# A change to a kernel

A Trainium2 kernel in raw Bass. Each change is traced through the code before it is run; then its result is given, and at the end why.

## The inputs

From the reference program:

~~~python
kernel_name = 'mk_seq_preln_d1_jaxref_r4_7b5705'
_drawn_inputs = setup_inputs
def setup_inputs(seed: int=0):
    np.random.seed(seed)
    _w = jnp.asarray
    def _L0_attn_setup():
        import jax, jax.numpy as jnp
        import numpy as np
        D_MODEL = 512
        N_HEADS = 32
        N_KV_HEADS = 8
        D_K = D_MODEL // N_HEADS
        REPS = N_HEADS // N_KV_HEADS
        B, S = (2, 512)
        key = jax.random.key(seed)
        ks = jax.random.split(key, 6)
        sd = 1.0 / np.sqrt(D_MODEL)
        return {'x': jax.random.normal(ks[0], (B, S, D_MODEL), jnp.float32), 'Wq': jax.random.normal(ks[1], (D_MODEL, N_HEADS * D_K), jnp.float32) * sd, 'bq': jnp.zeros((N_HEADS * D_K,), jnp.float32), 'Wk': jax.random.normal(ks[2], (D_MODEL, N_KV_HEADS * D_K), jnp.float32) * sd, 'bk': jnp.zeros((N_KV_HEADS * D_K,), jnp.float32), 'Wv': jax.random.normal(ks[3], (D_MODEL, N_KV_HEADS * D_K), jnp.float32) * sd, 'bv': jnp.zeros((N_KV_HEADS * D_K,), jnp.float32), 'Wo': jax.random.normal(ks[4], (N_HEADS * D_K, D_MODEL), jnp.float32) * sd, 'bo': jnp.zeros((D_MODEL,), jnp.float32)}
    _L0_attn_in = _L0_attn_setup()
    def _L0_ffn_setup():
        import jax, jax.numpy as jnp
        import numpy as np
        NUM_EXPERTS_PER_TOK = 2
        key = jax.random.key(seed)
        k1, k2, k3, k4 = jax.random.split(key, 4)
        B, S, D, O, E = (4, 512, 512, 512, 8)
        x = jax.random.normal(k1, (B, S, D), dtype=jnp.float32)
        gate_w = jax.random.normal(k2, (E, D), dtype=jnp.float32) * (1.0 / np.sqrt(D))
        expert_w = jax.random.normal(k3, (E, O, D), dtype=jnp.float32) * (1.0 / np.sqrt(D))
        expert_b = jax.random.normal(k4, (E, O), dtype=jnp.float32) * 0.01
        return {'x': x, 'gate_w': gate_w, 'expert_w': expert_w, 'expert_b': expert_b}
    _L0_ffn_in = _L0_ffn_setup()
    _d = {'L0_attn_x': _L0_attn_in['x'], 'L0_attn_Wq': _L0_attn_in['Wq'], 'L0_attn_bq': _L0_attn_in['bq'], 'L0_attn_Wk': _L0_attn_in['Wk'], 'L0_attn_bk': _L0_attn_in['bk'], 'L0_attn_Wv': _L0_attn_in['Wv'], 'L0_attn_bv': _L0_attn_in['bv'], 'L0_attn_Wo': _L0_attn_in['Wo'], 'L0_attn_bo': _L0_attn_in['bo'], 'L0_ffn_gate_w': _L0_ffn_in['gate_w'], 'L0_ffn_expert_w': _L0_ffn_in['expert_w'], 'L0_ffn_expert_b': _L0_ffn_in['expert_b']}
    _x0 = _d['L0_attn_x']
    _d['L0_attn_x'] = jax.random.normal(jax.random.fold_in(jax.random.key(seed), 1), (1, 2048, 512), dtype=_x0.dtype)
    del _x0
    return _d
def setup_inputs(seed=0):
    import zlib
    import numpy as np
    out = dict(_drawn_inputs(seed))
    spreads = {'L0_attn_bq': (0.0, 0.312),
     'L0_attn_bk': (0.0, 0.8),
     'L0_attn_bv': (0.0, 0.1),
     'L0_attn_bo': (0.0, 0.1)}
    factors = {'L0_ffn_expert_b': 8.0}
    for name, (base, spread) in spreads.items():
        noise = np.random.default_rng([zlib.crc32(name.encode()), seed]).standard_normal(out[name].shape)
        drawn = base * np.exp(spread * noise) if base else spread * noise
        out[name] = jnp.asarray(drawn.astype(out[name].dtype))
    for name, factor in factors.items():
        out[name] = (out[name] * factor).astype(out[name].dtype)
    return out
~~~

## The kernel

This version passes the check below. Parts that the changes do not touch are left out, as marked.

~~~python
from contextlib import ExitStack
import concourse.bass as bass
from concourse import mybir
ALU = mybir.AluOpType
ACT = mybir.ActivationFunctionType
AX = mybir.AxisListType
F32 = mybir.dt.float32
BF16 = mybir.dt.bfloat16
U32 = mybir.dt.uint32
F32R = mybir.dt.float32r
P = 128
EPS = 1e-5
def preln_attention_moe(nc, x, Wq, bq, Wk, bk, Wv, bv, Wo, bo, gate_w, expert_w, expert_b, out):
# ... lines 14 to 17 left out
    G = KVD // DK
    REP = D // KVD
    KD = D // P
    CH = 512
    NC = T // CH
    TT = CH // P
    NKT = T // P
    NKC = T // CH
    N = G * NC
# ... lines 27 to 38 left out
    BEHIND = 2
# ... lines 40 to 46 left out
    def maximum_of(i, kt):
        return (i + 1, AHEAD + 2 * kt) if kt < SPLIT else (i + 2, 2 * (kt - SPLIT))
# ... lines 49 to 73 left out
    sums_rec = nc.dram_tensor("sums_rec", [REP, CH], F32).ap()
# ... lines 75 to 77 left out
    with ExitStack() as ctx:
        def sb(name, shape, dt=F32):
            return ctx.enter_context(nc.sbuf_tensor(name, shape, dt))
# ... lines 81 to 86 left out
        def sem(name):
            return ctx.enter_context(nc.semaphore(name))
        bank = ctx.enter_context(nc.psum_tensor("bank", [P, 8, CH], F32))
# ... lines 90 to 101 left out
        before = sb("before", [P, P])
# ... lines 103 to 121 left out
        o_acc = sb("o_acc", [P, CH])
        sums = sb("sums", [P, CH // 32])
        rec_b = sb("rec_b", [P, CH])
# ... lines 125 to 146 left out
        (o_hl,), = in_turn([("o_hl", [P, 2, CH], F32R)])
        scratch_sb = sb("scratch", [P, CH])
# ... lines 149 to 161 left out
        (xT, parts, qf), = in_turn(
            [("xT", [P, NC, KD, CH], F32), ("parts", [P, 5, 2, CH], F32R), ("qf", [P, 5, CH], F32)])
# ... lines 164 to 171 left out
        (_, x_all), (_, q_st, arena_p, k_st, v_all) = in_turn(
            [("x_gap", [P, NKT * (W - D)], F32),
             ("x_all", [P, NKT, D], F32)],
            [("q_gap", [P, NKT * (W - D)], F32),
             ("q_st", [P, SLOTS, REP, CH], F32R),
# ... lines 177 to 181 left out
        (_, at_hi2, at_lo2, at_hi0, at_lo0, at_hi1, at_lo1), (we_hi, x2T_hi, x2T_lo), (_, wo_t, _) = in_turn(
            [("we_hi_early", [P, EA, KD, D], F32R), ("at_hi2", [P, KD, CH], F32R), ("at_lo2", [P, KD, CH], F32R),
             ("at_hi0", [P, KD, CH], F32R), ("at_lo0", [P, KD, CH], F32R), ("at_hi1", [P, KD, CH], F32R),
             ("at_lo1", [P, KD, CH], F32R)],
            [("we_hi", [P, E, KD, D], F32R), ("x2T_hi", [P, 2, KD, P], F32R), ("x2T_lo", [P, 2, KD, P], F32R)],
            [("we_hi_seven", [P, E - 1, KD, D], F32R), ("wo_t", [P, KD, D], F32), ("wo_t_end", [P, KD, D], F32)])
        lgT = pad_row[:, 0:CH]
# ... lines 189 to 194 left out
        fin = [(v_flat, pad_row[:, 0:D]), (rec_b[:, :], bo_sb[:, :]), (o_acc[:, :], scratch)]
# ... lines 196 to 252 left out
        o_ready = sem("o_ready")
# ... lines 254 to 355 left out
        def _(pool):
# ... lines 357 to 383 left out
                      allow_small_or_imprecise_dtypes=True).then_inc(pool_step, 1)
            pool.wait_ge(pool_step, 13)
            pool.iota(tok_no[:, :], [[P, NKT]], base=0, channel_multiplier=1,
                      allow_small_or_imprecise_dtypes=True).then_inc(pool_step, 1)
            pool.wait_ge(pool_step, 14)
            pool.wait_ge(ident_ready, 1)
            for r in HALVES:
                for slot in range(KSLOTS):
                    pool.dma_start(k_st[r + CROW:r + ROWS, slot, :].rearrange("p (r s) -> p r s", s=P).bitcast(F32),
                                   ones[0:2, :].unsqueeze(1).to_broadcast([2, T // P, P])).then_inc(ones_ready, 16)
            pool.memset(rec_b[:, :], 1.0).then_inc(pool_step, 1)
            def place_values(g):
                pool.tensor_copy(v_cur[:, :, 0:DK], v_all[:, :, bass.ds(g * DK, DK)]).then_inc(v_ready, 1)
            for p, (c, u) in enumerate(PROJ):
                if p == EARLY + 4:
                    pool.wait_ge(parts_ready, p)
                    pool.wait_ge(v_evac, NKT // 2)
                    place_values(0)
                    pool.wait_ge(v_ready, 1)
                if p == EARLY - 1:
                    pool.dma_start(wo_raw[:, :, :], Wo.rearrange("(k p) n -> p k n", p=P)).then_inc(wo_dma, 16)
                pool.wait_ge(hi_ready, p + 1)
                pool.tensor_tensor(parts[:, u, 1, :], qf[:, u, :], parts[:, u, 0, :].bitcast(F32),
                                   ALU.subtract).then_inc(parts_ready, 1)
            pool.wait_ge(parts_stored, 16 * len(PROJ))
            pool.dma_start(bo_sb[:, :], bo.partition_broadcast(P)).then_inc(wc_dma, 16)
            pool.wait_ge(proj_full, len(PROJ))
            def load_expert(e):
                pool.dma_start(we_raw[:, bass.ds(e, 1), :, :].squeeze(1),
                               expert_w[bass.ds(e, 1)].squeeze(0).rearrange("(k p) n -> p k n", p=P)).then_inc(wc_dma, 16)
            load_expert(0)
            assert E == G
            pool.wait_ge(pool_step, 15)
            def scatter(n):
                c = n // TT
                if n == 0:
                    pool.wait_ge(fill_dma, 16 * -(-NX // FILL))
                    pool.wait_ge(tok_ready, NC - 1)
                if n % TT == 0:
                    pool.wait_ge(slots_ready, c + 1)
                    if c == NC - 1:
                        pool.wait_ge(tok_ready, NC)
                pool.wait_ge(nmr_ready, n + 1)
                for a in range(2):
                    pool.indirect_dma_start(slots_x, bass.IndirectOffsetOnAxis(ap=slot_i[:, a, n:n + 1], axis=0),
                                            x2_all[:, n, :], None).then_inc(sc_dma[c], 16)
            def shift_parts(j):
                pool.wait_ge(maxq_ready, j + 1)
                pool.tensor_scalar(negated[:, :], max_q[:, :], -1.0, None, ALU.mult).then_inc(neg_step, 1)
                pool.wait_ge(neg_step, 2 + 2 * (j - 1) + 1)
                pool.tensor_copy(parts_q[:, 0, :], negated[:, :]).then_inc(neg_step, 1)
                pool.wait_ge(neg_step, 2 + 2 * (j - 1) + 2)
                pool.tensor_tensor(parts_q[:, 1, :], negated[:, :], parts_q[:, 0, :].bitcast(F32),
# ... lines 437 to 443 stand in the diff
                                   ).then_inc(sums_dma, 16)
                pool.wait_ge(rec_ready, i)
                pool.dma_start(sums_rec.rearrange("h (a q) -> (h a) q", a=32), sums[:, :]).then_inc(rec_dma, 16)
                if i == N:
                    scatter(0)
                pool.wait_ge(rec_dma, 16 * i)
                for h in range(REP):
                    pool.dma_start(rec_b[32 * h:32 * h + DK, :], sums_rec[h].partition_broadcast(DK)).then_inc(recb_dma, 16)
                if i == N:
                    scatter(1)
                pool.wait_ge(recb_dma, 16 * REP * i)
                pool.tensor_tensor(o_acc[:, :], o_acc[:, :], rec_b[:, :], ALU.mult).then_inc(o_norm, 1)
                pool.wait_ge(o_norm, i)
                if i > 1:
                    pool.wait_ge(o_dma, 16 * REP * (i - 1))
                    pool.wait_ge(eh_dma, 16 * min(i, E * KD))
                pool.tensor_copy(o_hl[:, 0, :], o_acc[:, :]).then_inc(o_hi, 1)
                pool.wait_ge(o_hi, i)
                pool.tensor_tensor(o_hl[:, 1, :], o_acc[:, :], o_hl[:, 0, :].bitcast(F32), ALU.subtract).then_inc(o_lo, 1)
                if i < N - 1:
                    shift_parts(i + 1)
                pool.wait_ge(o_lo, 2 + i)
                for h in range(REP):
                    row = (g * REP + h) * DK
                    pool.dma_start(at_parts[:, row:row + DK, qc * CH:(qc + 1) * CH].rearrange("a d q -> d a q"),
                                   o_hl[32 * h:32 * h + DK, :, :].bitcast(F32)).then_inc(o_dma, 16)
            def split_weights(q, i):
                e, k, half = q // KD, q % KD, q % 2
                pool.wait_ge(wc_dma, 16 * (1 + e + 1))
                pool.wait_ge(o_dma, 16 * REP * i)
                pool.tensor_copy(o_hl[:, half, :], we_raw[:, e, k, :]).then_inc(eh_ready, 1)
                pool.wait_ge(eh_ready, q + 1)
                pool.tensor_tensor(we_lo[:, e, k, :], we_raw[:, e, k, :], o_hl[:, half, :].bitcast(F32),
                                   ALU.subtract).then_inc(elo_ready, 1)
                pool.dma_start(we_his[e, k], o_hl[:, half, :].bitcast(F32)).then_inc(eh_dma, 16)
            def residual(c):
                pool.wait_ge(s_full, UNITS * (N - NC + c + 1))
                pool.dma_start(x2_all[:, c * TT:(c + 1) * TT, 0:D], x_t[:, c * TT:(c + 1) * TT, :]).then_inc(xr_dma, 16)
            def add_bias_o(c):
                pool.tensor_copy(x2_all[:, c * TT:(c + 1) * TT, TOK:TOK + 1],
                                 tok_no[:, c * TT:(c + 1) * TT].unsqueeze(2)).then_inc(tok_ready, 1)
                pool.wait_ge(xr_dma, 16 * (c + 1))
                for t in range(TT):
                    tile = x2_all[:, c * TT + t, 0:D]
                    pool.tensor_tensor(tile, tile, bo_sb[:, :], ALU.add).then_inc(xb_ready, 1)
            def fill_rows(z):
                n = min(FILL, NX - z)
                if z > 0:
                    pool.wait_ge(fill_dma, 16 * (z // FILL))
                pool.dma_start(slots_x[z * P:(z + n) * P, :].rearrange("(n p) d -> p n d", p=P),
                               pad_row[:, :].unsqueeze(1).to_broadcast([P, n, W])).then_inc(fill_dma, 16)
            shift_parts(1)
            for i in range(1, N):
# ... lines 497 to 507 left out
                if i >= N - NC + 1:
                    residual(i - (N - NC) - 1)
                    add_bias_o(i - (N - NC) - 1)
            residual(NC - 1)
            divide_outputs(N)
# ... lines 513 to 529 left out
        def _(sp):
# ... lines 531 to 549 left out
            def store_parts(p):
# ... lines 551 to 553 left out
                sp.dma_start(dst[:, :, c * CH:(c + 1) * CH].rearrange("a p s -> p a s"),
# ... lines 555 to 560 left out
            def load_queries(j):
                g, qc, slot = j // NC, j % NC, j % SLOTS
                src = [q_parts[a].rearrange("(f d) s -> d f s", d=DK)[:, g * REP:(g + 1) * REP, qc * CH:(qc + 1) * CH]
# ... lines 564 to 576 left out
            def load_attention(c):
                sp.wait_ge(o_dma, 16 * REP * (N - NC + c + 1))
# ... lines 579 to 583 left out
                for a in range(2):
                    sp.dma_start(at_hl[c][a][:, :, :].bitcast(F32),
                                 at_parts[a].rearrange("(k p) t -> p k t", p=P)[:, :, c * CH:(c + 1) * CH]).then_inc(at_dma[AT_PLACE[c]], 16)
# ... lines 587 to 602 left out
            for i in range(N):
                if i < N - 1:
# ... lines 605 to 608 left out
                if i + SLOTS < N:
# ... lines 610 to 634 left out
            sp.wait_ge(pv_done, PRING // REP + NKT * N)
            load_attention(2)
            sp.wait_ge(sums_dma, 16 * REP * N)
            load_hi(0)
            sp.wait_ge(recb_dma, 16 * REP * N)
# ... lines 640 to 683 left out
            for n in range(N_NEXT, NKT):
                store_tile(n)
            sp.wait_ge(out_dma, 16 * NKT)
        @block.scalar
        def _(act):
            for s, n in ((t_evac, 2), (p_ready, 3)):
                act.sem_inc(s, n)
            act.wait_ge(consts, 1)
            act.activation(table_warm[:, 0:1], eps_sb[:, :], ACT.Sqrt)
            act.wait_ge(x_ready, 2)
            act.dma_start(wk_sb[:, :, :], Wk.rearrange("(k p) n -> p k n", p=P)).then_inc(wk_dma, 16)
            act.wait_ge(consts, 6)
            act.dma_start(wg_sb[:, :, 0:E], gate_w.rearrange("(k p) n -> p k n", p=P)).then_inc(wg_dma, 16)
            act.dma_start(wq_sb[:, :, :], Wq.rearrange("(k p) n -> p k n", p=P)).then_inc(wq_dma, 16)
            act.dma_start(bo_col[:, :], bo.rearrange("(k p) -> p k", p=P), allow_slow_non_contiguous=True).then_inc(bc_dma, 16)
            act.dma_start(wv_sb[:, :, 0:KVD], Wv.rearrange("(k p) n -> p k n", p=P)).then_inc(wv_dma, 16)
            def deviation(c):
                act.wait_ge(mv_ready, c + 1)
                act.activation(std2[:, c * TT:(c + 1) * TT], mv[:, :, 1], ACT.Sqrt, bias=eps_sb[:, 0:1]).then_inc(std_ready, 1)
            def evacuate_transposes(c):
                for t in range(TT):
                    act.wait_ge(t_full, c * TT + t + 1)
                    act.activation(xT[:, c, :, t * P:(t + 1) * P],
                                   bank[:, 6 + t % 2, :].rearrange("p (k s) -> p k s", k=KD),
                                   ACT.Copy).then_inc(t_evac, 1)
            def evacuate_projection(p):
                u = PROJ[p][1]
                act.wait_ge(proj_full, p + 1)
                bias = bk_sb[:, 0:1] if u == 0 else bq_sb[:, u - 1:u]
                act.activation(qf[:, u, :], bank[:, PROJ_BANK[p], :], ACT.Identity, bias=bias).then_inc(proj_evac, 1)
                act.wait_ge(proj_evac, p + 1)
                act.activation(parts[:, u, 0, :], qf[:, u, :], ACT.Copy).then_inc(hi_ready, 1)
            deviation(0)
            evacuate_transposes(0)
            act.wait_ge(b_dma, 32)
            deviation(1)
            for p in range(5):
                evacuate_projection(p)
            for c in range(1, NC):
                evacuate_transposes(c)
                if c < NC - 1:
                    deviation(c + 1)
                act.wait_ge(parts_stored, 16 * (4 + c))
                evacuate_projection(4 + c)
            for p in range(EARLY, LAST):
                if PROJ[p][1] == 1:
                    act.wait_ge(parts_stored, 16 * p)
                evacuate_projection(p)
                if p == EARLY + 3:
                    act.wait_ge(wo_dma, 16)
                    act.activation(wo_hi[:, :, :], wo_raw[:, :, :], ACT.Copy).then_inc(wo_split, 1)
                    act.activation(table_warm[:, 1:2], eps_sb[:, :], ACT.Exp)
# ... lines 736 to 742 stand in the diff
                    if first and u == REP + 2:
                        evacuate_projection(LAST)
                    if not first and u == REP * (BEHIND - 1) + 3:
                        copy_outputs(i)
                    act.wait_ge(s_full, UNITS * i + u + 1)
                    if u % REP == 0:
                        act.wait_ge(pv_done, NKT * i + u // REP + 1)
                    act.activation(probs[:, u % PRING, :], bank[:, ring_bank(i, ("score", u)), :],
                                   ACT.Exp, scale=SCALE).then_inc(p_ready, 1)
            for i in range(N):
                round_(i)
            copy_outputs(N)
            def hi(dst, src):
                return act.activation(dst, src, ACT.Copy)
            def logits_evac(k):
                act.wait_ge(lg_full, k + 1)
                act.activation(lgT, bank[:, LG_BANK, :], ACT.Copy).then_inc(lgT_ready, 1)
            def deviation2(n):
                act.wait_ge(var_ready, n + 1)
                act.activation(std2[:, n:n + 1], mv2[:, n, 1:2], ACT.Sqrt, bias=eps_sb[:, 0:1]).then_inc(std2_ready, 1)
            for n in range(NKT):
                if n in LOGITS_AT:
                    logits_evac(LOGITS_AT[n])
                deviation2(n)
            def transposed_hi(s):
                q, b = number(s), ring(s, 2)
                act.wait_ge(xt_full, q + 1)
                hi(x2T_hi[:, b, :, :], bank[:, XT_BANK + b, :].rearrange("p (k s) -> p k s", k=KD)).then_inc(xt_hi, 1)
            def normalise_slots(s):
                b = ring(s)
                act.wait_ge(xs_dma[b], lap(s) * 16 + 16)
                act.activation(xs[:, b, 0:D], xs[:, b, 0:D], ACT.Identity, bias=xs[:, b, NMR:NMR + 1],
                               scale=xs[:, b, RSTD:RSTD + 1]).then_inc(xsn_ready, 1)
            def difference_exp(s):
                b = ring(s)
                act.activation(gate_d[:, b, :], xs[:, b, DIFF:DIFF + 1], ACT.Exp, scale=xs[:, b, RSTD:RSTD + 1]).then_inc(diff_exp, 1)
            def output_evac(s):
                n, b = number(s), ring(s)
                act.wait_ge(y_full, n + 1)
                act.wait_ge(gate_ready, n + 1)
                if not first_pass(s):
                    act.wait_ge(y_dma[b], lap(s) * 16)
                act.activation(ys[:, b, :], bank[:, b, :], ACT.Identity, scale=gate[:, b, :]).then_inc(y_evac, 1)
            def slot_step(s):
                last = isinstance(s, int) and s >= NS - 2
                if not last and s != S1 - 2:
                    normalise_slots(later(s, 2))
                if s != NS - 1:
                    transposed_hi(later(s, 1))
                    difference_exp(later(s, 1))
                output_evac(s)
                if s == S1 - 2:
# ... lines 795 to 807 left out
        def _(pe):
            pe.wait_ge(ident_ready, 1)
            pe.wait_ge(consts, 6)
            def transpose_chunk(c):
                for t in range(TT):
                    pe.wait_ge(xn_ready, c * TT + t + 1)
                    pe.wait_ge(t_evac, c * TT + t + 1)
                    for k in range(KD):
                        mm = pe.transpose(bank[:, 6 + t % 2, k * P:(k + 1) * P], xn[:, t, k * P:(k + 1) * P], ident[:, :])
                    mm.then_inc(t_full, 1)
            def projection_step(p, k):
# ... lines 819 to 823 left out
                mm = pe.matmul(bank[:, PROJ_BANK[p], :], w, xT[:, c, k, :], start=(k == 0), stop=(k == KD - 1))
                if k == KD - 1:
                    mm.then_inc(proj_full, 1)
            for c in range(NC):
# ... lines 828 to 830 left out
                if c == 0:
                    pe.wait_ge(wg_dma, 16)
                    pe.wait_ge(pool_step, 4)
                    for k in range(KD):
                        mm = pe.matmul(bank[:, 5, 304:304 + E], ones[:, :], wg_sb[:, k, 0:E], start=(k == 0),
# ... lines 836 to 849 left out
            for k in range(KD):
                mm = pe.matmul(bank[:, 5, 304:304 + E], bo_col[:, k:k + 1].to_broadcast([P, P]), wg_sb[:, k, 0:E],
                               start=(k == 0), stop=(k == KD - 1))
            mm.then_inc(bg_full, 1)
            for b in range(NKT // 2):
# ... lines 855 to 858 left out
                for t in range(2):
                    c, q = b // 2, (b % 2 * 2 + t) * P
                    for k in range(KD):
                        mm = pe.matmul(bank[:, 4 + b % 2, t * GV:(t + 1) * GV], xT[:, c, k, q:q + P],
                                       wv_sb[:, k, :], start=(k == 0), stop=(k == KD - 1))
                mm.then_inc(v_full, 1)
            def max_half(j, m, q):
                h, qt, half = m // (2 * TT), m // 2 % TT, m % 2
# ... lines 867 to 869 left out
                return pe.matmul(bank[:, 2 + 2 * (m % 2) + q, :], q_st[r:r + CROW, j % SLOTS, h, qt * P:(qt + 1) * P],
                                 k_st[r:r + CROW, key_slot(j // NC), (2 * half + q) * CH:(2 * half + q + 1) * CH],
# ... lines 872 to 879 left out
            def score_unit(i, u):
                kt, h = u // REP, u % REP
                ring_bank_free(i, ("score", u))
                r = HALVES[h % 2]
                pe.matmul(bank[:, ring_bank(i, ("score", u)), :], k_st[r:r + ROWS, key_slot(i // NC), kt * P:(kt + 1) * P],
                          q_st[r:r + ROWS, i % SLOTS, h, :], start=True, stop=True).then_inc(s_full, 1)
            def value_product(i, kt, part):
                if part == 0:
                    pe.wait_ge(p_ready, len(SBANKS) + UNITS * i + REP * (kt + 1))
                half = slice(part * CH // 2, (part + 1) * CH // 2)
                for h in range(REP):
                    mm = pe.matmul(bank[32 * h:32 * h + 32, 6, half], v_cur[:, kt, :],
                                   probs[:, (REP * kt + h) % PRING, half],
                                   start=(kt == 0 and part == 0), stop=(kt == NKT - 1 and part == 1),
# ... lines 894 to 915 left out
            def turn_wo(j):
                if j == 0:
                    pe.wait_ge(wo_dma, 16)
                    pe.wait_ge(m_done, 2 + MUNITS * N)
                for k in range(KD):
                    mm = pe.transpose(bank[:, 2 + j, k * P:(k + 1) * P], wo_raw[:, k, j * P:(j + 1) * P], ident[:, :])
                mm.then_inc(woT_full, 1)
            def wo_gates(part):
                if part == 0:
                    pe.wait_ge(woT_evac, KD)
                    for j in range(KD):
                        mm = pe.matmul(bank[32 * j:32 * j + 32, LG_BANK, :], wg_sb[:, j, :], wo_t[:, j, :],
                                       start=True, stop=True)
                    mm.then_inc(wq_full, 1)
                else:
                    pe.wait_ge(wq_evac, 1)
                    for k in range(KD):
                        mm = pe.matmul(bank[:, RK_BANK, k * 32:(k + 1) * 32], lgT[:, k * P:(k + 1) * P], quarters[:, :],
                                       start=True, stop=True)
                    mm.then_inc(ww_full, 1)
            def gate_logits(k):
# ... lines 937 to 939 left out
                    pe.wait_ge(lgT_ready, k)
                pe.wait_ge(at_dma[AT_PLACE[k]], at_count(k))
                for part in range(2):
                    for d in range(KD):
                        mm = pe.matmul(bank[32 * d:32 * d + 32, LG_BANK, :], wowc[:, d, :],
                                       at_hl[k][part][:, d, :].bitcast(F32), start=(part == 0), stop=(part == 1),
                                       skip_group_check=True)
                mm.then_inc(lg_full, 1)
            def logits_back(k):
                pe.wait_ge(lgT_ready, k + 1)
                if k > 0:
                    pe.wait_ge(rank_read, k)
                for t in range(TT):
                    n = k * TT + t
                    mm = pe.matmul(bank[:, RK_BANK, n * E:(n + 1) * E], lgT[:, t * P:(t + 1) * P], quarters[:, 0:E],
                                   start=True, stop=True)
                mm.then_inc(gl_full, 1)
            def ranks(k):
                out_ = bank[:, RK_BANK, P + k * TT * E:P + (k + 1) * TT * E]
                pe.wait_ge(chosen_ready, k + 1)
                if k in COUNTED:
                    pe.wait_ge(sum_ready, k + 1)
                    pe.matmul(bank[:, RK_BANK, 256:256 + E], ones[:, :], chosen_sum[:, k + 1, :], start=True, stop=True)
                if k > 0:
                    pe.wait_ge(sum_ready, k)
                    pe.matmul(out_.rearrange("p (n e) -> p n e", e=E), ones[:, :],
                              chosen_sum[:, k:k + 1, :].to_broadcast([P, TT, E]), start=True, stop=False)
                pe.matmul(out_, before[:, :], chosen[:, k * TT:(k + 1) * TT, :].rearrange("p n e -> p (n e)"),
                          start=(k == 0), stop=False)
                for t in range(TT - 1):
                    mm = pe.matmul(out_[:, (t + 1) * E:TT * E].rearrange("p (n e) -> p n e", e=E), ones[:, :],
                                   chosen[:, k * TT + t:k * TT + t + 1, :].to_broadcast([P, TT - 1 - t, E]),
                                   start=False, stop=(t == TT - 2))
                mm.then_inc(rank_full, 1)
            def gates_step(what, k):
                if what == "logits":
                    gate_logits(k)
                elif what == "back":
                    logits_back(k)
                else:
                    ranks(k)
            def attention_step(i, kt):
                j, m = maximum_of(i, kt)
                with_max = j < N
                if kt == 0:
                    pe.wait_ge(shift_dma, 1 + 128 * (i + 1))
                if kt == SPLIT and with_max:
                    pe.wait_ge(q_dma, 16 * NQD * (j + 1))
                    if j % NC == 0:
                        pe.wait_ge(kr_dma, 16 * NKD * (j // NC))
                def values(part):
                    if kt >= BEHIND:
# ... lines 992 to 998 stand in the diff
                    elif kt == 0:
                        projection_step(LAST, part)
                    elif part == 0:
                        projection_step(LAST, 2)
                        projection_step(LAST, 3)
                if with_max:
                    max_unit(j, m)
                score_unit(i, REP * kt)
                score_unit(i, REP * kt + 1)
                maxima_first = i > 0 and kt == BEHIND
                if with_max and maxima_first:
                    max_unit(j, m + 1)
                values(0)
                if with_max and not maxima_first:
                    max_unit(j, m + 1)
                score_unit(i, REP * kt + 2)
                score_unit(i, REP * kt + 3)
                values(1)
                if i == N - 2 and kt in TURN_WO:
                    for j in range(2):
                        turn_wo(2 * TURN_WO.index(kt) + j)
                if i == N - 2 and kt in WO_GATES:
                    wo_gates(WO_GATES.index(kt))
                if i == N - 1 and kt in GATES:
                    gates_step(*GATES[kt])
            for i in range(N):
                for kt in range(NKT):
                    attention_step(i, kt)
            for kt in range(NKT - BEHIND, NKT):
                for part in range(2):
                    value_product(N - 1, kt, part)
            def product(out_, lhs, rhs, first=True):
                terms = [(lhs[0], rhs[0]), (lhs[1], rhs[0]), (lhs[0], rhs[1])]
                for q, (a, w) in enumerate(terms):
                    for k in range(KD):
                        mm = pe.matmul(out_, a(k), w(k), start=(first and q == 0 and k == 0),
                                       stop=(q == 2 and k == KD - 1))
                return mm
            pe.wait_ge(p_ready, len(SBANKS) + UNITS * N)
            pe.wait_ge(wlo_ready, 1)
            def attention_tile(n):
                c, q = n // TT, slice(n % TT * P, (n % TT + 1) * P)
                pe.wait_ge(at_dma[AT_PLACE[c]], at_count(c))
                if n >= len(WO_BANKS):
                    pe.wait_ge(x2_ready, n - len(WO_BANKS) + 1)
                product(bank[:, WO_BANKS[n % len(WO_BANKS)], :],
                        [lambda k: at_hl[c][0][:, k, q], lambda k: at_hl[c][1][:, k, q]],
                        [lambda k: wo_hi[:, k, :], lambda k: wo_lo[:, k, :]]).then_inc(wo_full, 1)
            for n in range(NKT):
                if n in LOGITS_AT:
                    gate_logits(LOGITS_AT[n])
                attention_tile(n)
                if n in BACK_AT:
                    logits_back(BACK_AT[n])
                if n in RANKS_AT:
                    ranks(RANKS_AT[n])
            def transpose_slots(s):
                q, b, b2 = number(s), ring(s), ring(s, 2)
                pe.wait_ge(xsn_ready, q + 1)
                pe.wait_ge(xt_evac, q + 1)
                for k in range(KD):
                    mm = pe.transpose(bank[:, XT_BANK + b2, k * P:(k + 1) * P], xs[:, b, k * P:(k + 1) * P], ident[:, :])
                mm.then_inc(xt_full, 1)
            def slot_step(s):
                n, b, b2 = number(s), ring(s), ring(s, 2)
                if s == S1:
                    pe.wait_ge(list_ready, 2)
                expert = pe.value_load(expert_i[0:1, bass.ds(n, 1)], min_val=0, max_val=E - 1)
                if s != NS - 1:
                    transpose_slots(later(s, 1))
                pe.wait_ge(xt_evac, 2 + n + 1)
                pe.wait_ge(y_evac, n + 1)
                pe.wait_ge(bias_chosen, n + 1)
                pe.matmul(bank[:, b, :], bias_row[:, b2:b2 + 1].to_broadcast([P, P]), be_hl, start=True, stop=False)
                product(bank[:, b, :], [lambda k: x2T_hi[:, b2, k, :], lambda k: x2T_lo[:, b2, k, :]],
# ... lines 1074 to 1080 stand in the diff
            pe.wait_ge(list_ready, 1)
            transpose_slots(0)
            for s in range(HEAD):
                slot_step(s)
            with pe.Fori(0, LAPS) as m:
                for j in range(UNROLL):
                    slot_step((m, j))
            for s in range(REST, NS):
                slot_step(s)
        @block.vector
        def _(dve):
            for s, n in ((pv_done, PRING // REP), (m_done, 2),
                         (shift_dma, 1), (o_lo, 2), (o_ready, 1),
                         (xt_evac, 2), (y_evac, SR)):
                dve.sem_inc(s, n)
            dve.memset(eps_sb[:, :], EPS).then_inc(consts, 1)
            dve.memset(v_cur[:, :, DK:2 * DK], 1.0).then_inc(consts, 1)
            dve.memset(pad_row[:, :], 0.0).then_inc(consts, 1)
            dve.memset(wg_sb[:, :, :], 0.0).then_inc(consts, 1)
            dve.wait_ge(consts, 4)
            dve.memset(pad_row[:, TOK:TOK + 1], NO_TOKEN).then_inc(consts, 1)
            dve.wait_ge(ident_ready, 1)
            dve.reduce_sum(quarters[:, :], ident[:, :].rearrange("p (k e) -> p e k", e=32), AX.X).then_inc(consts, 1)
            def chain(s, base):
                n = [0]
                def link(ins):
                    n[0] += 1
                    ins.then_inc(s, 1)
                    dve.wait_ge(s, base + n[0])
                    dve.sem_inc(dve_passed, 1)
                return link
            STEPS_N = TT * 2 + 1
            def normalise_chunk(c):
                link = chain(step_n, STEPS_N * c)
                for t in range(TT):
                    dve.wait_ge(x_ready, t + 1 if c == 0 else TT + c)
                    link(dve.bn_stats(stats[:, t, :], x_all[:, bass.ds(c * TT + t, 1), :].squeeze(1)))
                for t in range(TT):
                    link(dve.bn_aggr(mv[:, t, :], stats[:, t, :]))
                dve.sem_inc(mv_ready, 1)
                dve.wait_ge(std_ready, c + 1)
                link(dve.reciprocal(rstd[:, :], std2[:, c * TT:(c + 1) * TT]))
                if c > 0:
                    dve.wait_ge(t_full, TT * c)
                for t in range(TT):
                    dve.tensor_scalar(xn[:, t, :], x_all[:, bass.ds(c * TT + t, 1), :].squeeze(1), mv[:, t, 0:1],
                                      rstd[:, t:t + 1], ALU.subtract, ALU.mult).then_inc(xn_ready, 1)
            def centre_gates():
                dve.wait_ge(gm_full, 1)
                dve.wait_ge(wv_dma, 16)
                sums_ = bank[:, 5, 304:304 + E].unsqueeze(1).to_broadcast([P, KD, E])
                dve.scalar_tensor_tensor(wv_sb[:, :, KVD:GV], sums_, -1.0 / D, wg_sb[:, :, 0:E], ALU.mult,
# ... lines 1133 to 1135 left out
            def evacuate_values(b):
                tiles, both = slice(2 * b, 2 * b + 2), bank[:, 4 + b % 2, 0:2 * GV].rearrange("p (t n) -> p t n", t=2)
# ... lines 1138 to 1149 left out
            dve.tensor_copy(bo_gate[:, :], bank[:, 5, 304:304 + E]).then_inc(bg_ready, 1)
# ... lines 1151 to 1154 left out
            def reduce_unit(j, m):
                dve.wait_ge(m_full, MUNITS * j + m + 1)
                dve.reduce_max(max_kc[:, m:m + 1], bank[:, 2 + 2 * (m % 2):4 + 2 * (m % 2), :].rearrange("p a s -> p (a s)"),
# ... lines 1158 to 1197 left out
            def choose_first(k):
                tiles = slice(k * TT, (k + 1) * TT)
                logits, sums_ = chosen[:, tiles, :], bank[:, RK_BANK, k * TT * E:(k + 1) * TT * E]
# ... lines 1201 to 1213 left out
            def place_rows(k):
                dve.wait_ge(rank_full, k + 1)
                rank = bank[:, RK_BANK, P + k * TT * E:P + (k + 1) * TT * E].rearrange("p (n e) -> p n e", e=E)
                link(dve.tensor_tensor(pick[:, :, :], rank, region[:, :, :], ALU.add))
                if k in COUNTED:
                    link(dve.tensor_copy(have[:, :], bank[:, RK_BANK, 256:256 + E]))
# ... lines 1220 to 1256 left out
            def next_tiles():
                tiles_for(pair_of[:, 1, 2, :], have[:, :])
            def other_tiles(part, lo=S1, hi=NS):
                mine, left = slice(lo, hi), [P, hi - lo, GROUPS * E]
                of, first, upto_pair = pair_of[:, 0], pair_of[:, 1], pair_of[:, 2]
                number_ = slot_no[:, lo - S1:hi - S1, :]
                flat = lambda pairs: pairs.rearrange("p a e -> p (a e)").unsqueeze(1).to_broadcast(left)
                if part == 0:
                    tiles_for(tiles_of[:, 1, :], have[:, :])
                    link(dve.tensor_tensor(of[:, 0:GROUPS - 1, :], first[:, 1:GROUPS, :], first[:, 0:GROUPS - 1, :], ALU.subtract))
                    link(dve.tensor_tensor(of[:, GROUPS - 1, :], tiles_of[:, 1, :], first[:, GROUPS - 1, :], ALU.subtract))
                    link(dve.tensor_tensor(pair_grid[:, :, :, :], of.unsqueeze(2).to_broadcast([P, GROUPS, E, E]),
                                           upto[:, :, :].unsqueeze(1).to_broadcast([P, GROUPS, E, E]), ALU.mult))
                    link(dve.reduce_sum(upto_pair, pair_grid[:, :, :, :], AX.X))
                    for a in range(1, GROUPS):
                        link(dve.tensor_scalar(upto_pair[:, a, :], upto_pair[:, a, :], upto_pair[:, a - 1, E - 1:E], None, ALU.add))
                elif part == 1:
                    link(dve.tensor_tensor(pair_done[:, :, :], flat(upto_pair), number_.to_broadcast(left), ALU.is_le))
                    link(dve.reduce_sum(expert_f[:, 2, mine], pair_done[:, :, :], AX.X))
                    link(dve.scalar_tensor_tensor(expert_f[:, 0, mine], pair_done[:, :, E - 1], -float(E),
                                                  expert_f[:, 2, mine], ALU.mult, ALU.add))
                    for a in range(1, GROUPS - 1):
                        link(dve.scalar_tensor_tensor(expert_f[:, 0, mine], pair_done[:, :, (a + 1) * E - 1], -float(E),
                                                      expert_f[:, 0, mine], ALU.mult, ALU.add))
                elif part == 2:
                    link(dve.tensor_tensor(pair_done[:, :, :], pair_done[:, :, :], flat(of), ALU.mult))
                    link(dve.reduce_sum(expert_f[:, 1, mine], pair_done[:, :, :], AX.X))
                    link(dve.scalar_tensor_tensor(expert_f[:, 1, mine], expert_f[:, 0, mine], float(NKT),
                                                  expert_f[:, 1, mine], ALU.mult, ALU.subtract))
                    link(dve.tensor_tensor(expert_f[:, 1, mine], expert_f[:, 1, mine], number_[:, :, 0], ALU.add))
                else:
                    link(dve.tensor_tensor(pair_done[:, :, :], expert_f[:, 2, mine].unsqueeze(2).to_broadcast(left),
                                           pair_no[:, :, :].to_broadcast(left), ALU.is_equal))
                    link(dve.tensor_tensor(pair_done[:, :, :], pair_done[:, :, :], flat(first), ALU.mult))
                    link(dve.reduce_sum(expert_f[:, 2, mine], pair_done[:, :, :], AX.X))
                    link(dve.tensor_tensor(expert_f[:, 1, mine], expert_f[:, 1, mine], expert_f[:, 2, mine], ALU.add))
                    list_out(lo, hi - lo)
            def turned_wo(j):
                dve.wait_ge(woT_full, j + 1)
                dve.tensor_copy(wo_t[:, j, :], bank[:, 2 + j, :]).then_inc(woT_evac, 1)
            def lower_wo():
                dve.wait_ge(wo_split, 1)
                dve.tensor_tensor(wo_lo[:, :, :], wo_raw[:, :, :], wo_hi[:, :, :], ALU.subtract).then_inc(wlo_ready, 1)
            def take_quarters():
                dve.wait_ge(wq_full, 1)
                dve.wait_ge(fill_dma, 16 * -(-NX // FILL))
                dve.tensor_copy(lgT, bank[:, LG_BANK, :]).then_inc(wq_evac, 1)
            def take_gates():
                both = bank[:, RK_BANK, 0:KD * 32].rearrange("p (k e) -> p k e", k=KD)
                dve.wait_ge(ww_full, 1)
                dve.tensor_copy(wowc[:, :, :], both).then_inc(ww_ready, 1)
            def logits_evac(k):
                dve.wait_ge(lg_full, k + 1)
# ... lines 1310 to 1315 stand in the diff
                last = i_is(N - 1)
                for kt in range(NKT):
                    for half in range(2):
# ... lines 1319 to 1324 stand in the diff
                        turn_shift(i + 1)
                    if kt == SPLIT - 1 and not last:
                        combine_max(i + 1)
                        dve.wait_ge(maxq_ready, i + 2)
            round_(0)
            with dve.Fori(1, N - 2) as i:
                round_(i)
            round_(N - 2)
            for j in range(KD):
                turned_wo(j)
            take_quarters()
            take_gates()
            lower_wo()
            logits_evac(0)
            reciprocal_sums(N - 1)
            choose_first(0)
            choose_second(0)
            logits_evac(1)
            place_rows(0)
            choose_first(1)
            choose_second(1)
            place_rows(1)
            dve.wait_ge(shift_dma, 1 + 128 * N)
            full_tiles()
            full_tiles_taken()
            def residual_add(n):
                tile = x2_all[:, n, 0:D]
                dve.wait_ge(wo_full, n + 1)
                dve.wait_ge(xb_ready, n + 1)
                dve.tensor_tensor(tile, bank[:, WO_BANKS[n % len(WO_BANKS)], :], tile, ALU.add).then_inc(x2_ready, 1)
            def statistics(n):
                dve.wait_ge(x2_ready, n + 1)
                dve.bn_stats(stats2[:, :], x2_all[:, n, 0:D]).then_inc(stats_ready, 1)
                dve.wait_ge(stats_ready, n + 1)
                dve.bn_aggr(mv2[:, n, :], stats2[:, :]).then_inc(var_ready, 1)
            def scaling(n):
                rstd2, nmr2 = x2_all[:, n, RSTD:RSTD + 1], x2_all[:, n, NMR:NMR + 1]
                dve.wait_ge(std2_ready, n + 1)
                dve.reciprocal(rstd2, std2[:, n:n + 1]).then_inc(rstd_ready, 1)
                dve.wait_ge(rstd_ready, n + 1)
                dve.scalar_tensor_tensor(nmr2, mv2[:, n, 0:1], -1.0, rstd2, ALU.mult, ALU.mult).then_inc(nmr_ready, 1)
            def biases_zero():
                dve.wait_ge(o_norm, N)
                dve.memset(be_raw, 0.0).then_inc(be_zero, 1)
            def biases_split():
                lower = slice(BLO, BROWS)
                dve.wait_ge(be_dma, 32)
                dve.wait_ge(o_dma, 16 * REP * N)
                link(dve.tensor_copy(be_hl, be_raw))
                dve.tensor_tensor(be_hl[lower, :], be_raw[lower, :], be_hl[lower, :].bitcast(F32),
                                  ALU.subtract).then_inc(be_ready, 1)
            for n in range(NKT):
                residual_add(n)
                statistics(n)
                if n == 0:
                    reciprocal_sums(N)
# ... lines 1381 to 1395 left out
            def transposed_lo(s):
                q, b = number(s), ring(s, 2)
                dve.wait_ge(xt_hi, q + 1)
                dve.tensor_tensor(x2T_lo[:, b, :, :], bank[:, XT_BANK + b, :].rearrange("p (k s) -> p k s", k=KD),
# ... lines 1400 to 1478 left out
~~~

## The check

Each version is built for the chip and then run in the instruction-level simulator with its race detector on. The run must end, and the outputs must be finite and agree with the reference within bounds. A version can fail by a data race, a semaphore race, a deadlock, NaN or inf, wrong values, a read of memory that it has not written, or a refusal by the build. The simulator fills memory that was never written with NaN and refuses most reads of bytes that still belong to an earlier tile.

## Change 1, to the kernel above

~~~diff
--- before.py
+++ after.py
@@ -437,7 +437,7 @@
                                    ALU.subtract).then_inc(neg_ready, 1)
             def divide_outputs(i):
                 g, qc = (i - 1) // NC, (i - 1) % NC
-                pool.wait_ge(o_ready, i + 1)
+                pool.wait_ge(o_ready, 1 + 2 * i)
                 for h in range(REP):
                     row = 32 * h + DK
                     pool.dma_start(sums[32 * h:32 * h + 32, :], o_acc[row:row + 1, :].rearrange("o (a q) -> o a q", a=32)
@@ -736,7 +736,7 @@
             def copy_outputs(i):
                 act.wait_ge(pv_done, PRING // REP + NKT * i)
                 act.wait_ge(o_lo, 1 + i)
-                act.activation(o_acc[:, :], bank[:, 6, :], ACT.Copy).then_inc(o_ready, 1)
+                act.activation(o_acc[:, 0:CH // 2], bank[:, 6, 0:CH // 2], ACT.Copy).then_inc(o_ready, 1)
             def round_(i):
                 first = isinstance(i, int) and i == 0
                 for u in range(UNITS):
@@ -992,7 +992,7 @@
                         if kt == BEHIND and part == 0:
                             pe.wait_ge(v_ready, i // NC + 1)
                             pe.wait_ge(proj_evac, len(PROJ))
-                            pe.wait_ge(o_ready, i + 1)
+                            pe.wait_ge(o_ready, 1 + 2 * i)
                         value_product(i, kt - BEHIND, part)
                     elif i > 0:
                         value_product(i - 1, NKT + kt - BEHIND, part)
@@ -1074,7 +1074,7 @@
                         [lambda k: we_hi[:, bass.ds(expert, 1), k, :].squeeze(1),
                          lambda k: we_lo[:, bass.ds(expert, 1), k, :].squeeze(1)], first=False).then_inc(y_full, 1)
             pe.wait_ge(x2_ready, NKT)
-            pe.wait_ge(o_ready, N + 1)
+            pe.wait_ge(o_ready, 1 + 2 * N)
             pe.wait_ge(elo_ready, E * KD)
             pe.wait_ge(hi_dma, 16 * E)
             pe.wait_ge(be_ready, 1)
@@ -1310,6 +1310,9 @@
                 if k > 0:
                     dve.wait_ge(gl_full, k)
                 dve.tensor_copy(lgT, bank[:, LG_BANK, :]).then_inc(lgT_ready, 1)
+            def copy_outputs(i):
+                dve.wait_ge(o_ready, 2 * i)
+                dve.tensor_copy(o_acc[:, CH // 2:CH], bank[:, 6, CH // 2:CH]).then_inc(o_ready, 1)
             def round_(i):
                 def i_is(n):
                     return isinstance(i, int) and i == n
@@ -1319,6 +1322,8 @@
                         j, m = maximum_of(i, kt)
                         if not isinstance(i, int) or j < N:
                             reduce_unit(j, m + half)
+                        if kt == BEHIND - 1 and half == 1 and not i_is(0):
+                            copy_outputs(i)
                         if kt == 5 and half == 0 and not i_is(0):
                             reciprocal_sums(i)
                     if kt == TURN and not last:
~~~

### Trace

**Step 1. The hunks in order.**
- Pool `divide_outputs`: the wait on `o_ready` goes from `i + 1` to `1 + 2 * i`, ahead of the DMA reads and the multiply of `o_acc`.
- ACT `copy_outputs`: the copy covers columns 0:256 of `o_acc` and bank 6. It still increments `o_ready` by 1.
- PE `values`: the wait before `value_product` refills bank 6 becomes `1 + 2 * i`.
- PE before the slot phase: the wait becomes `1 + 2 * N`.
- DVE: a new `copy_outputs(i)` waits for `o_ready` at `2 * i`, copies columns 256:512, and increments `o_ready`.
- DVE `round_`: calls it at `kt == BEHIND - 1 and half == 1 and not i_is(0)`.

**Step 2. Constants.** The inputs give D = 512, KVD = 8 × 16 = 128, DK = 16 and T = 2048. So G = 8, REP = 4, CH = 512, NC = 4, NKT = 16 and N = 32. `BEHIND` is 2. DVE adds 1 to `o_ready` at the start through `(o_ready, 1)`.

**Step 3. The count in the first trips.** In round 0 PE waits for `1 + 2 * 0` = 1, which the seed meets. In round 1 the ACT copy makes the count 2, DVE's wait for 2 passes, and its copy makes 3. Pool `divide_outputs(1)` and PE in round 1 both wait for 3. In round 2 ACT makes 4, DVE makes 5, and the waiters want 5. The scheme asks for two increments per finished round, and these trips supply both.

**Step 4. Can ACT's increment for round 2 stand in for DVE's of round 1?** ACT first meets `act.wait_ge(o_lo, 1 + i)`, which is 3 for i = 2. The seed of `o_lo` is 2, so `divide_outputs(1)` must have issued and finished its subtract. Pool got there only after `o_ready` reached 3, which includes DVE's copy. The increments therefore alternate in a fixed order, and no wait is met by the wrong one.

**Step 5. Bank 6 and `o_acc` in the middle trips.** Does DVE read bank 6 while ACT does? The Trainium skill's PSUM page says two engines on one bank and quadrant at once raise a collision, even on disjoint columns. DVE waits for `2 * i`, which ACT's instruction supplies on completion, so the two reads are serial. The same chain carries ACT's `pv_done` wait, so all products of round i − 1 have landed. PE's next write to bank 6 comes after `1 + 2 * i`, which includes DVE's read. The old readers of `o_acc` are behind ACT's `o_lo` wait. The operands are fp32, with the PSUM source read and the SBUF destination written by DVE, and the halves have equal shape [128, 256]. Nothing is wrong here.

**Step 6. Does DVE's new wait stall a middle round, say i = 10?** DVE stops after reducing both maxima of kt = 1. ACT copies at u = 4 × 1 + 3 = 7, after the products issued by PE at kt = 0 and 1. PE's score units 6 and 7 come before `values(1)` of kt = 1, and ACT reaches its copy only after the exponential of unit 6. At kt = 2, PE takes `max_unit(j, m)` and, because `maxima_first` holds, `max_unit(j, m + 1)` before `values(0)` and its wait for 21. By the two-slot use of banks 2 to 5, those maxima need the reductions of kt = 1, which DVE did before its wait. The bodies of `ring_bank_free` and `max_unit` are partly left out, but the printed order shows no cycle. Middle rounds proceed.

**Step 7. Which values of i does DVE really serve?** The call sites printed are:

`round_(0)`, `with dve.Fori(1, N - 2) as i: round_(i)`, `round_(N - 2)`.

With an exclusive end, as the loop followed by an explicit `round_(N - 2)` implies, that is i = 0, then 1 to 29, then 30. Round 31 is never called on DVE. The lines after `round_(N - 2)` are printed without a gap: `turned_wo`, `take_quarters`, `take_gates`, `lower_wo`, `logits_evac(0)`, `reciprocal_sums(N - 1)`, and so on. The tail makes the reciprocal calls for N − 1 and N explicitly, the latter under `if n == 0` in the tile loop. No matching `copy_outputs(N - 1)` or `copy_outputs(N)` stands there, and the diff has no hunk in that tail. ACT by contrast runs `for i in range(N): round_(i)` and then `copy_outputs(N)`, so it copies for i = 1 to 32.

Could a left-out line hold the call? The DVE function is new with this change, and the diff changes no left-out line, so an older line could not have been written to call it. The bodies of the helpers called in the tail are likewise unchanged.

**Step 8. Follow the count to the end.** After DVE's copies for i = 1 to 30, `o_ready` is 1 + 60 = 61. In round 31 ACT copies its half and makes it 62. PE at `attention_step(31, 2)` then meets `pe.wait_ge(o_ready, 1 + 2 * i)`, which is 63. Pool's `divide_outputs(31)` wants 63 too.

Who could add the missing 1? ACT's next increment is `copy_outputs(N)`. It waits for `pv_done` to include all 32 × 16 products, and the products of round 31 are behind PE's blocked wait. It also wants `o_lo` at 33, which needs `divide_outputs(31)`. ACT itself stalls earlier in round 31, once the score banks run dry because PE has stopped.

DVE gets no further than this tail allows: `reciprocal_sums(N - 1)`, whose body is left out, serves sums that Pool sends only after its blocked wait. In any case no DVE instruction in the tail increments `o_ready`. The count stays at 62 for ever.

**Step 9. Does something fail earlier?** Up to round 30 both halves of `o_acc` are written each time before Pool reads them, so no unwritten columns are read. The right half of round 31 would be stale, but every reader is behind a wait that never passes. PE's final wait for `1 + 2 * N` = 65 is likewise out of reach, but it is met later than the one for 63.

Is an inclusive `Fori` end a way out? It would run round 30 twice, and would still not perform copy 31.

**Step 10. Weighing.** The handshake is sound for rounds 1 to 30 on the printed lines: no race, illegal operand or bank conflict shows. The missing DVE copies for i = 31 and 32 leave `o_ready` one short at 62 while PE and Pool wait for 63. That holds on every schedule and comes before any value could be wrong at an output. The forecast is a deadlock in the last attention round.

Verdict before the run: it deadlocks (chance of passing: 3 in 100).

### Result

The version deadlocked.

~~~text
DeadlockException: Deadlock detected!
simulate(): machine quiescent with 10 timeline(s) still parked — deadlock:
  Core 0: ACT waits for PE, PE waits for ACT.
  The program has branches, so an instruction said to be still to come may never run.
  Core 0: ACT is stuck at I-7979 (Activation, kernel.py:750): s_full (Sem136) is 1994 and must be >= 1995. PE I-20400 (Matmult, kernel.py:884) would add 1, but comes 5 instructions after I-20394, where PE is stuck; 53 more instructions would add to it.
  Core 0: PE is stuck at I-20394 (EventSemaphore, just before kernel.py:891): o_ready (Sem149) is 62 and must be >= 63. ACT I-8101 (Activation, kernel.py:739) would add 1, but comes 68 instructions after I-7979, where ACT is stuck.
  Core 0: SP is stuck at I-2444 (EventSemaphore, just before kernel.py:585): eh_dma (Sem166) is 496 and must be >= 512. PL I-1375 (DMACopy, kernel.py:478) would add 16, but comes 20 instructions after I-1346, where PL is stuck.
  Core 0: DVE is stuck at I-23095 (TensorCopy, kernel.py:1312): lg_full (Sem191) is 0 and must be >= 1. PE I-20433 (Matmult, kernel.py:944) would add 1, but comes 31 instructions after I-20394, where PE is stuck; 3 more instructions woul
~~~

## Trying a fix

Steps 7 and 8 found it. PE's `o_ready` is 62, must be 63; DVE, past `round_(N - 2)`, waits for `lg_full` in `logits_evac(0)`. The tail must supply copy N - 1 after `take_gates()` but before that wait, and can supply copy N after `place_rows(1)`. The message's end is cut.

~~~diff
--- before.py
+++ after.py
@@ -1341,4 +1341,5 @@
             take_gates()
             lower_wo()
+            copy_outputs(N - 1)
             logits_evac(0)
             reciprocal_sums(N - 1)
@@ -1350,4 +1351,5 @@
             choose_second(1)
             place_rows(1)
+            copy_outputs(N)
             dve.wait_ge(shift_dma, 1 + 128 * N)
             full_tiles()
~~~

The tail copies raise `o_ready` to 63 and 65, the counts PE and Pool want. Copy 31 waits only for ACT's half, reached before PE needs `lg_full` served. Copy 32 waits for the end of round 31, whose gate steps DVE has served by `place_rows(1)`, and for Pool, served by `reciprocal_sums(N - 1)`. The risk is a dependence in left-out lines that closes a cycle at copy 32; the printed order makes that unlikely. Chance of passing: 90 in 100.

The patched version passed the check.

The pass confirms that the two tail calls supply both halves and counts 63 and 65; the patched version was not run on a chip. It cures the fault and keeps the split, but holds `full_tiles()` behind copy N. "must supply copy N - 1 after `take_gates()`" is too narrow: PE's `wo_gates` waits for `turned_wo` and `take_quarters()`, not for `take_gates()`, so on the printed lines copy N - 1 fits right after `take_quarters()`. On those lines copy N fits right before `reciprocal_sums(N)` too. Neither place was run. The forecast guessed at the left-out `GATES`.

## Why change 1 failed

The rule comes from the code: with the waits at `1 + 2 * i`, each copy for i = 1 to N must raise `o_ready` by 2, in this version by 1 from ACT and 1 from DVE. Before the change ACT alone copied all columns in every round from 1 on and after the last, so DVE's shorter run of `round_` did not matter. A chip would hang too (not run): the Trainium skill's page on debugging hangs names unsatisfiable semaphore waits as a cause.

The trace in hindsight. Steps 7 and 8 decided it: DVE's calls end at N − 2. Step 8 misplaces DVE's stop: "DVE gets no further than this tail allows: `reciprocal_sums(N - 1)`". `logits_evac(0)` stands before that call, and DVE is parked there. That does not alter the cycle, since `lg_full` also waits on PE. Step 6 rested partly on the left-out bodies of `max_unit` and `ring_bank_free`; the run reaching round 31 settles that rounds 1 to 30 do not stall. The exclusive `Fori` end, inferred in step 7, agrees with 61 before ACT's copy.

To carry over. When one engine's copy is split with a second engine and the waits are rescaled to two increments a round, count the rounds each engine actually runs, including peeled first and last rounds and the tail after the loop.
